# A change to a kernel

A Trainium2 kernel in raw Bass. Each change is traced through the code before it is run; then its result is given, and at the end why.

## The inputs

The reference program's inputs, by name, type and shape:

~~~text
L0_attn_u: float32 [8, 1024, 128]
L0_attn_Win: float32 [128, 128]
L0_attn_b_in: float32 [128]
L0_attn_Wg: float32 [128, 128]
L0_attn_bg: float32 [128]
L0_attn_Wout: float32 [128, 128]
L0_attn_bout: float32 [128]
L0_attn_convw: float32 [128, 3]
L0_attn_convb: float32 [128]
L0_attn_A: float32 [128, 16]
L0_attn_Wb: float32 [128, 16]
L0_attn_bb: float32 [16]
L0_attn_Wc: float32 [128, 16]
L0_attn_bc: float32 [16]
L0_attn_Wdt: float32 [128, 128]
L0_attn_bdt: float32 [128]
L0_ffn_Wg: float32 [8, 128]
L0_ffn_W1: float32 [8, 341, 128]
L0_ffn_W2: float32 [8, 341, 128]
L0_ffn_W3: float32 [8, 128, 341]
~~~

## The kernel

This version passes the check below. Parts that the changes do not touch are left out, as marked.

~~~python
from contextlib import ExitStack
import concourse.bass as bass
from concourse import mybir
F32 = mybir.dt.float32
F32R = mybir.dt.float32r
ALU = mybir.AluOpType
ACT = mybir.ActivationFunctionType
AX = mybir.AxisListType
P = 128
EXP_LN = "natural_log_exp_and_others"
HALF = 512
I32 = mybir.dt.int32
U32 = mybir.dt.uint32
LAG = 3
RING = 4
PAIR = 2
def wait(eng, sem, value):
    if not isinstance(value, int) or value > 0:
        eng.wait_ge(sem, value)
def build(nc, u, Win, b_in, Wg, bg, Wout, bout, convw, convb, A, Wb, bb, Wc, bc, Wdt, bdt,
          Wgate, W1, W2, W3, out):
    B, T, D = u.shape
    N = A.shape[1]
    NT = T // P
    E, H, _ = W1.shape
    HC = -(-H // P)
    HP = HC * P
    assert E == NT and E * H % 2 == 0
    group_of = [0] * 5 + [1] * (B - 5)
    tokens = [group_of.count(g) * T for g in range(2)]
# ... lines 31 to 33 left out
    slots = [-(-((2 * t + E * (P - 1)) // P) // RING) * RING for t in tokens]
    first_slot = [0, slots[0]]
    S = sum(slots)
    assert D == P and T == 2 * HALF and N == 16
    with ExitStack() as ctx:
        def sb(name, shape, dt=F32):
            return ctx.enter_context(nc.sbuf_tensor(name, shape, dt))
# ... lines 41 to 48 left out
        raw = sb("raw", [P, 2 * RB + E * HC, D])
# ... lines 50 to 52 left out
        x1_row = [sb(f"x1_row{i}", [P, NT, D]) for i in range(2)]
# ... lines 54 to 61 left out
        slot_expert = sb("slot_expert", [1, S], I32)
        slot_from = sb("slot_from", [1, S], I32)
# ... lines 64 to 72 left out
        def sb(name, shape, dt=F32):
            return own.enter_context(nc.sbuf_tensor(name, shape, dt))
        win = sb("win", [P, D])
        wg = sb("wg", [P, D])
        wdt = sb("wdt", [P, D])
        wout = sb("wout", [P, D])
# ... lines 79 to 86 left out
        bout_r = sb("bout_r", [1, HALF])
        ones_r = sb("ones_r", [1, P])
        pick = sb("pick", [4 * N, 2 * N, P], F32R)
        u_in = sb("u_in", [P, NT, D])
        u_res = sb("u_res", [P, NT, D])
# ... lines 92 to 103 left out
        state = sb("state", [P, RING, T])
        c_all = sb("c_all", [P, PAIR, T])
        prod = sb("prod", [P, RING, T])
        yz = sb("yz", [P, T])
        res = sb("res", [P, NT, D])
        x1_t = yz
        wgate_t = sb("wgate_t", [P, E])
        wgate = sb("wgate", [E, D])
        before = sb("before", [P, P])
# ... lines 113 to 115 left out
        logit2 = sb("logit2", [P, E, NT])
        top1 = sb("top1", [P, E, NT])
        top2 = sb("top2", [P, E, NT])
        chosen = sb("chosen", [P, E, NT])
        rank = sb("rank", [P, E, NT])
        part = sb("part", [P, E, NT])
        best = sb("best", [P, NT])
        place_f = sb("place_f", [P, 2, NT])
        best2 = sb("best2", [P, NT])
        index = sb("index", [P, NT])
        running = sb("running", [P, E * NT + 1])
        count = sb("count", [P, E])
        offset = sb("offset", [P, E])
        lane = sb("lane", [P, 1])
        SM = max(slots)
        slot_no = sb("slot_no", [1, SM])
        n_tiles = sb("n_tiles", [P, E])
        n_tiles_i = sb("n_tiles_i", [P, E], I32)
        done_at = sb("done_at", [P, E])
        passed = sb("passed", [1, SM, E])
        t_expert = sb("t_expert", [1, SM])
        t_tile = sb("t_tile", [1, SM])
        t_used = sb("t_used", [1, SM])
        ones_e = sb("ones_e", [P, E])
        own.close()
        def sb(name, shape, dt=F32):
            return ctx.enter_context(nc.sbuf_tensor(name, shape, dt))
# ... lines 143 to 149 stand in the diff
        x_hi = sb("x_hi", [P, 2, P], F32R)
        x_lo = sb("x_lo", [P, 2, P], F32R)
        act1 = sb("act1", [P, 2, H])
        hid = sb("hid", [P, 2, HP])
        hid_hi = sb("hid_hi", [P, HP], F32R)
        hid_lo = sb("hid_lo", [P, HP], F32R)
        y_slot = sb("y_slot", [P, RING, D])
        y_place = sb("y_place", [P, 2, B * NT], U32)
        y_sum = y_slot[:, 0:2, 0:B * NT]
        x1_rows = nc.dram_tensor("x1_rows", (B * T, D), F32, kind="Internal").ap()
        x_sorted = nc.dram_tensor("x_sorted", (tiles * P, D), F32, kind="Internal").ap()
        y_sorted = nc.dram_tensor("y_sorted", (S * P, D), F32, kind="Internal").ap()
        ps_b = ps("ps_b", [P, T])
        ps_c = ps("ps_c", [P, T])
        ps_y = ps("ps_y", [P, T])
        ps_s = ps("ps_s", [P, T])
        w_loaded = sem("w_loaded")
        const_ready = sem("const_ready")
        pick_ready = sem("pick_ready")
        u_loaded, ures_loaded = sem("u_loaded"), sem("ures_loaded")
        raw_loaded = sem("raw_loaded")
        x1_saved = [sem("x1_saved0"), sem("x1_saved1")]
        x1t_in, x1t_ready = sem("x1t_in"), sem("x1t_ready")
        logit_in, logit_ready = sem("logit_in"), sem("logit_ready")
        count_ready, rank_in, rank_drained = sem("count_ready"), sem("rank_in"), sem("rank_drained")
        place_ready, route_step = sem("place_ready"), sem("route_step")
        scattered = [[sem(f"scattered{g}{i}") for i in range(2)] for g in range(2)]
# ... lines 177 to 179 left out
        prep_in, prep_hi, prep_lo = sem("prep_in"), sem("prep_hi"), sem("prep_lo")
        result_step, y_place_ready = sem("result_step"), sem("y_place_ready")
        gap_exp, gate_step = sem("gap_exp"), sem("gate_step")
        xs_loaded = [sem(f"xs_loaded{i}") for i in range(RING)]
        xt_in, xhi_ready, xlo_ready = sem("xt_in"), sem("xhi_ready"), sem("xlo_ready")
        h1_in, h2_in, silu_ready, hid_ready = sem("h1_in"), sem("h2_in"), sem("silu_ready"), sem("hid_ready")
        ht_in, hthi_ready, htlo_ready = sem("ht_in"), sem("hthi_ready"), sem("htlo_ready")
        yo_in, ys_ready = sem("yo_in"), sem("ys_ready")
        y_saved = [sem(f"y_saved{i}") for i in range(RING)]
# ... lines 189 to 200 left out
        c_ready, prod_ready, y_added = sem("c_ready"), sem("prod_ready"), sem("y_added")
        yz_ready, out_in, res_ready = sem("yz_ready"), sem("out_in"), sem("res_ready")
        stats_ready, agg_part, lnv_ready, rstd_ready, x1_ready = sem("stats_ready"), sem("agg_part"), sem("lnv_ready"), sem("rstd_ready"), sem("x1_ready")
        out_stored = sem("out_stored")
        u_v = u.rearrange("b (n p) d -> b p n d", p=P)
        out_v = out.rearrange("b (n p) d -> b p n d", p=P)
        x1_v = x1_rows.rearrange("(b n p) d -> b p n d", p=P, n=NT)
        col = lambda v: v.rearrange("(p o) -> p o", o=1)
        row = lambda v: v.rearrange("(o p) -> o p", o=1)
        weight_loads = (
            [(win[:], Win), (b_in_c[:], col(b_in)), (wg[:], Wg), (bg_c[:], col(bg)), (cw[:], convw), (cb[:], col(convb)),
             (wdt[:], Wdt), (bdt_c[:], col(bdt)), (a_dn[:], A), (wout[:], Wout)]
            + [(wbc[:, k * N:(k + 1) * N], (Wb, Wc)[k % 2]) for k in range(4)]
            + [(bbc_c[k * N:(k + 1) * N, :], col((bb, bc)[k % 2])) for k in range(4)]
            + [(wgate[:], Wgate)]
            + [(bout_r[:, k * D:(k + 1) * D], row(bout)) for k in range(4)])
        CONSTANTS = 22
        ROUTE = 21
        TABLE = 16
        MIX = 6
        WEIGHTS = 16 * len(weight_loads)
        block = ctx.enter_context(nc.Block())
        def rows(eng, body):
            body(0, 0, first=True, last=False)
            body(1, 1, first=False, last=False)
            with eng.Fori(0, 2) as pair:
                body(pair * 2 + 2, 0, first=False, last=False)
# ... lines 228 to 244 stand in the diff
        ps_h1 = ps_b[:, 0:HE]
# ... lines 246 to 252 stand in the diff
        def _(sp):
            sp.dma_start(u_in[:], u_v[0]).then_inc(u_loaded, 16)
            for dst, src in weight_loads:
                sp.dma_start(dst, src).then_inc(w_loaded, 16)
            def body(b, par, first, last):
                if not last:
                    wait(sp, ut_in, b + 1)
                    sp.dma_start(u_in[:], u_v[b + 1]).then_inc(u_loaded, 16)
                wait(sp, res_ready, b)
                sp.dma_start(u_res[:], u_v[b]).then_inc(ures_loaded, 16)
                if first:
                    for raw, w in ((raw1, W1), (raw2, W2)):
                        flat = w.rearrange("e h d -> (e h) d")
                        full = E * H // P
                        sp.dma_start(raw[:, 0:full, :], flat[0:full * P].rearrange("(k p) d -> p k d", p=P)).then_inc(raw_loaded, 16)
                        sp.dma_start(raw[0:E * H - full * P, full, :], flat[full * P:]).then_inc(raw_loaded, 16)
                    sp.dma_start(raw3[:, :, 0:H], W3.rearrange("e d h -> d e h")).then_inc(raw_loaded, 16)
                else:
                    if not isinstance(b, int) or b >= 2:
                        wait(sp, x1_saved[par], (b - par) * 8)
                    wait(sp, x1_ready, b)
                    sp.dma_start(x1_v[b - 1], x1_row[1 - par][:]).then_inc(x1_saved[1 - par], 16)
            rows(sp, body)
            sp.wait_ge(x1_ready, B)
            sp.dma_start(x1_v[B - 1], x1_row[1][:]).then_inc(x1_saved[1], 16)
            def load_slot(s, r):
                if not isinstance(s, int) or s >= RING:
                    wait(sp, xt_in, s - RING + 1)
                tile = sp.value_load(slot_from[0:1, bass.ds(s, 1)], min_val=0, max_val=tiles - 1)
                sp.dma_start(x_slot[:, r, :], x_sorted[bass.ds(tile * P, P)]).then_inc(xs_loaded[r], 16)
# ... lines 283 to 287 left out
            for r in range(RING):
# ... lines 289 to 292 left out
            with sp.Fori(1, slots[0] // RING) as i:
                for r in range(RING):
                    load_slot(i * RING + r, r)
# ... lines 296 to 299 left out
            with sp.Fori(slots[0] // RING, S // RING) as i:
                for r in range(RING):
                    load_slot(i * RING + r, r)
# ... lines 303 to 307 left out
        def _(pool):
# ... lines 309 to 316 left out
            nc.gpsimd.memset(raw3[:, :, H:HP], 0.0).then_inc(const_ready, 1)
# ... lines 318 to 323 left out
            for part in range(2):
                nc.gpsimd.affine_select(out=stage, in_=stage, compare_op=ALU.not_equal, fill=1.0,
                                        base=-2 * N * part, pattern=[[-1, 2 * N], [0, P]],
                                        channel_multiplier=1).then_inc(const_ready, 1)
                pool.wait_ge(const_ready, 13 + part)
# ... lines 329 to 338 left out
            def scatter(b, par, j):
                for k in range(2):
                    nc.gpsimd.indirect_dma_start(x_sorted[:, :], bass.IndirectOffsetOnAxis(place[par][:, k, j:j + 1], 0),
                                                 x1_row[par][:, j, :], None).then_inc(scattered[group(b)][par], 16)
            def pad(g, e):
                if e == 0:
                    pool.wait_ge(table_ready, g + 1)
                nc.gpsimd.indirect_dma_start(x_sorted[:, :], bass.IndirectOffsetOnAxis(pad_place[g][:, e:e + 1], 0),
                                             zeros[:], None).then_inc(padded[g], 16)
            def body(b, par, first, last):
                past = not isinstance(b, int) or b >= 2
                for n in range(N):
# ... lines 351 to 353 left out
                    if past and n == N - 1:
                        turn = b // 2 if isinstance(b, int) and b < 7 else (1 if isinstance(b, int) else None)
                        if turn is None:
                            wait(pool, scattered[0][par], (b - par) * (8 * 2 * NT))
                        else:
                            pool.wait_ge(scattered[group(b - 2)][par], turn * 16 * 2 * NT)
# ... lines 360 to 363 left out
                    if not first or n >= RING:
                        wait(pool, y_added, g - RING + 1)
                    nc.gpsimd.tensor_tensor(prod[:, n % RING, :], state[:, n % RING, :], c_all[:, n % PAIR, :],
# ... lines 367 to 369 left out
                    if last and n >= NT:
# ... lines 371 to 378 left out
            for b in range(B):
                if b == 0:
                    pool.wait_ge(y_place_ready, 2)
                    pool.wait_ge(ys_ready, slots[0] + RING)
                if b == group_of.count(0):
                    for r in range(RING):
                        pool.wait_ge(y_saved[r], 16 * S // RING)
                done = y_sorted[0:slots[0] * P, :] if group_of[b] == 0 else y_sorted[:, :]
                for j in range(b * NT, (b + 1) * NT):
                    for k in range(2):
                        nc.gpsimd.indirect_dma_start(y_got[k][:, j, :], None, done,
                                                     bass.IndirectOffsetOnAxis(y_place[:, k, j:j + 1], 0)).then_inc(y_gathered[b], 16)
        @block.tensor
        def _(pe):
            def halves(dst, lhs, rhs, start=True, stop=True):
                for h in range(2):
                    s = slice(h * HALF, (h + 1) * HALF)
                    ins = nc.tensor.matmul(dst[:, s], lhs, rhs[:, s], start=start, stop=stop)
                return ins
            def transpose_u(b):
                wait(pe, u_loaded, (b + 1) * 16)
                for j in range(NT):
                    ins = nc.tensor.transpose(ps_s[:, j * P:(j + 1) * P], u_in[:, j, :], ident[:])
                ins.then_inc(ut_in, 1)
            def project_x(b):
                wait(pe, ut_ready, b + 1)
                halves(ps_s, win[:], u_t).then_inc(x_in, 1)
            def project_z(b):
                wait(pe, xpad_ready, b + 1)
                halves(ps_s, wg[:], u_t).then_inc(z_in, 1)
            def project_dt(b):
                wait(pe, xs_ready, b + 1)
                wait(pe, z_ready, b + 1)
                halves(ps_s, wdt[:], xs).then_inc(dt_in, 1)
            def project_bc(b):
                wait(pe, dtabs_ready, b + 1)
                wait(pe, dtrelu_ready, b + 1)
                halves(ps_s[0:4 * N], wbc[:], xs).then_inc(bc_in, 1)
            def project_out(b):
                wait(pe, yz_ready, b + 1)
                for h in range(2):
                    nc.tensor.matmul(ps_s[:, h * HALF:(h + 1) * HALF], ones_r[:], bout_r[:], start=True, stop=True)
                for j in range(NT):
                    ins = nc.tensor.matmul(ps_s[:, j * P:(j + 1) * P], yz[:, j * P:(j + 1) * P], wout[:],
                                           start=False, stop=True, skip_group_check=True)
                ins.then_inc(out_in, 1)
            def add_state(b, n):
# ... lines 426 to 428 left out
                halves(ps_y, ident[:], prod[:, n % RING, :], start=n == 0, stop=n == N - 1).then_inc(y_added, 1)
# ... lines 430 to 437 left out
            def transpose_x1(b, par):
                wait(pe, x1_ready, b + 1)
                for j in range(NT):
                    ins = nc.tensor.transpose(ps_s[:, j * P:(j + 1) * P], x1_row[par][:, j, :], ident[:])
                ins.then_inc(x1t_in, 1)
            def route_logits(b):
                wait(pe, x1t_ready, b + 1)
                for j in range(NT):
                    ins = nc.tensor.matmul(ps_s[:, j * E:(j + 1) * E], x1_t[:, j * P:(j + 1) * P], wgate_t[:],
                                           start=True, stop=True)
                ins.then_inc(logit_in, 1)
            def rank_tokens(b):
                wait(pe, count_ready, b + 1)
                nc.tensor.matmul(ps_s[:, 0:E], before[:], count[:], start=True, stop=True)
                nc.tensor.matmul(ps_s[:, E:2 * E], ones[:], count[:], start=True, stop=True).then_inc(rank_in, 1)
# ... lines 453 to 461 left out
            def body(b, par, first, last):
                for n in range(N):
# ... lines 464 to 468 left out
                    if n == LAG + 1 and not first:
                        if isinstance(b, int) and b == 1:
# ... lines 471 to 474 left out
                    if n == LAG + 6 and not first:
                        wait(pe, res_ready, b)
                        if not last:
# ... lines 478 to 481 left out
                    if n == LAG + 11 and not first:
                        if last:
# ... lines 484 to 487 left out
                    if not last:
# ... lines 489 to 496 left out
                        if n == LAG + 4:
                            project_z(b + 1)
                        if n == LAG + 8:
                            if not first:
                                wait(pe, logit_ready, b)
                            project_dt(b + 1)
                        if n == LAG + 9:
                            project_bc(b + 1)
            rows(pe, body)
            for n in range(N - LAG, N):
                add_state(B - 1, n)
            pe.wait_ge(rank_drained, B - 1)
            project_out(B - 1)
            pe.wait_ge(res_ready, B)
            transpose_x1(B - 1, 1)
            route_logits(B - 1)
            pe.wait_ge(logit_ready, B)
            rank_tokens(B - 1)
            pe.wait_ge(raw_loaded, 16 * 5)
            for i, (kind, cols, width, _) in enumerate(preps):
                if i >= 2:
                    pe.wait_ge(prep_lo, i - 1)
                for c in range(0, width, P):
                    if kind == 3:
                        src, n = raw3.rearrange("d e h -> d (e h)")[:, cols + c:cols + c + P], P
                    else:
                        n = min(P, width - c)
# ... lines 524 to 578 stand in the diff
                wait(act, ut_in, b + 1)
                wait(act, z_in, b)
                nc.scalar.copy(u_t[:], ps_s[:]).then_inc(ut_ready, 1)
            def evacuate_x(b):
                wait(act, x_in, b + 1)
                wait(act, conv_ready, b)
                nc.scalar.activation(x_pad[:, 1:T + 1], ps_s[:], ACT.Identity, bias=b_in_c[:]).then_inc(xpad_ready, 1)
            def silu_z(b, par):
                wait(act, z_in, b + 1)
                wait(act, yz_ready, b - 1)
                nc.scalar.activation(z[par][:], ps_s[:], ACT.Silu, bias=bg_c[:]).then_inc(z_ready, 1)
            def silu_x(b):
                wait(act, conv_ready, b + 1)
                nc.scalar.activation(xs[:], xs[:], ACT.Silu).then_inc(xs_ready, 1)
                act.preload_act_table_set(EXP_LN)
            def abs_dt(b):
                wait(act, dt_in, b + 1)
                wait(act, dt_ready, b)
                nc.scalar.activation(dt_abs[:], ps_s[:], ACT.Abs, bias=bdt_c[:]).then_inc(dtabs_ready, 1)
            def relu_dt(b):
                wait(act, dt_ready, b)
                nc.scalar.activation(dt_relu[:], ps_s[:], ACT.Relu, bias=bdt_c[:]).then_inc(dtrelu_ready, 1)
            def exp_dt(b):
                wait(act, dtabs_ready, b + 1)
                nc.scalar.activation(dt_abs[:], dt_abs[:], ACT.Exp, scale=-1.0).then_inc(dtexp_ready, 1)
            def ln_dt(b):
                wait(act, dtexp_ready, b + 1)
                nc.scalar.activation(dt_abs[:], dt_abs[:], ACT.Ln, bias=1.0).then_inc(dtln_ready, 1)
            def evacuate_bc(b):
                wait(act, bc_in, b + 1)
                wait(act, bclo_ready, b)
                nc.scalar.activation(bc_val[:], ps_s[0:4 * N, :], ACT.Identity, bias=bbc_c[:]).then_inc(bcval_ready, 1)
            def round_bc(b, par):
                wait(act, bcval_ready, b + 1)
                wait(act, bC_ready, (b - 1) * N)
                nc.scalar.copy(bc_split[par][:], bc_val[:]).then_inc(bchi_ready, 1)
# ... lines 615 to 620 left out
            def evacuate_x1(b):
                wait(act, x1t_in, b + 1)
                wait(act, logit_in, b)
                nc.scalar.copy(x1_t[:], ps_s[:]).then_inc(x1t_ready, 1)
# ... lines 625 to 628 left out
            nc.scalar.copy(wgate_t[:], ps_y[:, 0:E]).then_inc(wgate_ready, 1)
# ... lines 630 to 633 left out
            nc.scalar.copy(pick[:], prod[0:4 * N, :, :].rearrange("q a (r m) -> q (a r) m", m=P)).then_inc(pick_ready, 1)
# ... lines 635 to 640 left out
            def body(b, par, first, last):
                for n in range(N):
# ... lines 643 to 652 left out
                    nc.scalar.copy(c_all[:, n % PAIR, :], ps_c[:]).then_inc(c_ready, 1)
                    if not first:
                        if n == LAG + 3:
                            row_ln(b - 1)
                        if n == LAG + 4:
                            row_rstd(b - 1)
                        if n == LAG + 6:
                            evacuate_x1(b - 1)
                    if not last:
                        if n == LAG + 2:
                            evacuate_u(b + 1)
                        if n == LAG + 3:
                            evacuate_x(b + 1)
                        if n == LAG + 5:
                            silu_z(b + 1, 1 - par)
                            silu_x(b + 1)
                        if n == LAG + 8:
                            abs_dt(b + 1)
                            relu_dt(b + 1)
                        if n == LAG + 9:
                            evacuate_bc(b + 1)
                            exp_dt(b + 1)
                        if n == LAG + 10:
                            round_bc(b + 1, 1 - par)
                            ln_dt(b + 1)
            rows(act, body)
            row_ln(B - 1)
            row_rstd(B - 1)
            evacuate_x1(B - 1)
            act.wait_ge(route_step, B * ROUTE)
# ... lines 683 to 702 stand in the diff
                act.dma_start(y_sorted[bass.ds(s * P, P)], y_slot[:, r, :]).then_inc(y_saved[r], 16)
# ... lines 704 to 710 stand in the diff
                if not last:
                    round_x(s + 1, (r + 1) % 2)
                if not isinstance(s, int) or s >= 2:
                    save_slot(s - 2, (r - 2) % RING)
            all_slots(act, slot)
            round_hidden(S - 1)
            for s in (S - 2, S - 1):
                save_slot(s, s % RING)
            act.preload_act_table_set(EXP_LN)
            for b in range(B):
                act.wait_ge(mix_step, MIX * (b + 1))
                nc.scalar.activation(lnv[:], var[:], ACT.Ln, bias=eps_c[:], scale=1.0 / P).then_inc(mix_ln, 1)
                act.wait_ge(mix_ln, b + 1)
                if b:
                    act.wait_ge(mix_ready, b)
                nc.scalar.activation(rstd[:], lnv[:], ACT.Exp, scale=-0.5).then_inc(mix_rstd, 1)
        @block.vector
        def _(dve):
            def conv(b):
                wait(dve, xpad_ready, b + 1)
                wait(dve, dtx_ready, b)
                wait(dve, bc_in, b)
                nc.vector.tensor_scalar(xs[:], x_pad[:, 0:T], cw[:, 0:1], cb[:], ALU.mult, ALU.add).then_inc(conv_part, 1)
                wait(dve, conv_part, 2 * b + 1)
                nc.vector.scalar_tensor_tensor(out=xs[:], in0=x_pad[:, 1:T + 1], scalar=cw[:, 1:2], in1=xs[:],
                                               op0=ALU.mult, op1=ALU.add).then_inc(conv_part, 1)
                wait(dve, conv_part, 2 * b + 2)
                nc.vector.scalar_tensor_tensor(out=xs[:], in0=x_pad[:, 2:T + 2], scalar=cw[:, 2:3], in1=xs[:],
                                               op0=ALU.mult, op1=ALU.add).then_inc(conv_ready, 1)
            def sum_dt(b, par):
# ... lines 741 to 744 left out
                nc.vector.tensor_tensor(dt[par][:], dt_relu[:], dt_abs[:], ALU.add).then_inc(dt_ready, 1)
# ... lines 746 to 749 left out
            def low_bc(b, par):
                wait(dve, bchi_ready, b + 1)
                lo = slice(2 * N, 4 * N)
                nc.vector.tensor_tensor(bc_split[par][lo, :], bc_val[lo, :], bc_split[par][lo, :].bitcast(F32),
                                        ALU.subtract).then_inc(bclo_ready, 1)
            def drive_of(b, par, n):
# ... lines 756 to 759 left out
                if not isinstance(g, int) or g >= PAIR:
                    wait(dve, state_ready, g - PAIR + 1)
                nc.vector.tensor_tensor(drive[:, n % PAIR, :], dtx[par][:], ps_b[:], ALU.mult).then_inc(drive_ready, 1)
            def scan(b, n):
# ... lines 764 to 766 left out
                if not isinstance(g, int) or g >= RING:
                    wait(dve, prod_ready, g - RING + 1)
                nc.vector.tensor_tensor_scan(state[:, n % RING, :], decay[:, n % PAIR, :], drive[:, n % PAIR, :], 0.0,
                                             ALU.mult, ALU.add).then_inc(state_ready, 1)
# ... lines 771 to 775 left out
            def residual(b, par):
                wait(dve, out_in, b + 1)
                wait(dve, ures_loaded, (b + 1) * 16)
                nc.vector.tensor_tensor(res[:].rearrange("p n d -> p (n d)"), ps_s[:],
                                        u_res[:].rearrange("p n d -> p (n d)"), ALU.add).then_inc(res_ready, 1)
                wait(dve, res_ready, b + 1)
                for j in range(NT):
                    ins = nc.vector.bn_stats(stats[:, j, :], res[:, j, :])
                ins.then_inc(stats_ready, 1)
            def aggregate(b):
                wait(dve, stats_ready, b + 1)
                nc.vector.tensor_tensor(mean[:], stats[:, :, 1], stats[:, :, 4], ALU.add)
                nc.vector.tensor_tensor(dif[:], stats[:, :, 1], stats[:, :, 4], ALU.subtract)
                nc.vector.tensor_tensor(sq[:], stats[:, :, 2], stats[:, :, 5], ALU.add).then_inc(agg_part, 1)
# ... lines 790 to 793 left out
                nc.vector.scalar_tensor_tensor(out=var[:], in0=dif[:], scalar=P / 4.0, in1=sq[:],
                                               op0=ALU.mult, op1=ALU.add).then_inc(agg_part, 1)
            def normalise(b, par):
                wait(dve, rstd_ready, b + 1)
                wait(dve, prod_ready, (b + 1) * N)
                for j in range(NT):
                    ins = nc.vector.tensor_scalar(x1_row[par][:, j, :], res[:, j, :], mean[:, j:j + 1], rstd[:, j:j + 1],
                                                  ALU.subtract, ALU.mult)
                ins.then_inc(x1_ready, 1)
# ... lines 803 to 806 left out
            def choose(b):
                k = [0]
                def link(ins):
                    k[0] += 1
                    ins.then_inc(route_step, 1)
                    wait(dve, route_step, b * ROUTE + k[0])
                wait(dve, logit_in, b + 1)
                ins = nc.vector.tensor_copy(logit[:], ps_s[:, 0:E * NT].rearrange("p (j e) -> p e j", e=E))
                ins.then_inc(logit_ready, 1)
                wait(dve, logit_ready, b + 1)
                def pick_top(values, top, dst):
                    link(nc.vector.tensor_reduce(dst[:], by_tile(values), AX.X, ALU.max))
                    link(nc.vector.tensor_tensor(top[:], values[:], each_expert(dst), ALU.is_equal))
                    link(nc.vector.tensor_tensor(top[:], top[:], first_high[:], ALU.mult))
                    link(nc.vector.tensor_reduce(index[:], by_tile(top), AX.X, ALU.max))
                    link(nc.vector.tensor_tensor(top[:], first_high[:], each_expert(index), ALU.is_equal))
                pick_top(logit, top1, best)
                link(nc.vector.scalar_tensor_tensor(out=flat(logit2), in0=flat(top1), scalar=-3.0e38, in1=flat(logit),
                                                    op0=ALU.mult, op1=ALU.add))
                pick_top(logit2, top2, best2)
                nc.vector.tensor_tensor(gap[:, bass.ds(b * NT, NT)], best2[:], best[:], ALU.subtract)
                link(nc.vector.tensor_tensor(chosen[:], top1[:], top2[:], ALU.add))
                link(nc.vector.tensor_tensor_scan(running[:, 1:], ones[:, 0:E * NT], flat(chosen), 0.0, ALU.mult, ALU.add))
                nc.vector.tensor_tensor(count[:], running[:, NT::NT], running[:, 0:E * NT:NT], ALU.subtract).then_inc(count_ready, 1)
                assert k[0] == ROUTE - 8
            def locate(b, par):
                g = group(b)
                k = [ROUTE - 8]
                def link(ins):
                    k[0] += 1
                    ins.then_inc(route_step, 1)
# ... lines 838 to 841 left out
                link(nc.vector.tensor_tensor(offset[:], offset[:], ps_s[:, 0:E], ALU.add))
                nc.vector.tensor_tensor(base[g][:], base[g][:], ps_s[:, E:2 * E], ALU.add).then_inc(rank_drained, 1)
                link(nc.vector.tensor_tensor(flat(rank), running[:, 1:], flat(chosen), ALU.subtract))
                link(nc.vector.tensor_tensor(rank[:], rank[:], each_tile(offset), ALU.add))
                for i, top in enumerate((top1, top2)):
                    link(nc.vector.tensor_tensor(part[:], top[:], rank[:], ALU.mult))
                    link(nc.vector.tensor_reduce(place_f[:, i, :], by_tile(part), AX.X, ALU.add))
                nc.vector.tensor_copy(place[par][:], place_f[:])
                nc.vector.tensor_copy(places[:, :, bass.ds(b * NT, NT)], place_f[:]).then_inc(place_ready, 1)
                assert k[0] == ROUTE
            def tables(g):
                n, o, k = slots[g], first_slot[g], [g * TABLE]
                def link(ins):
                    k[0] += 1
                    ins.then_inc(table_step, 1)
                    dve.wait_ge(table_step, k[0])
                number, one = slot_no[:, 0:n], slice(0, 1)
                by_slot = lambda t: t[one, :].unsqueeze(1).broadcast_to([1, n, E])
                dve.wait_ge(rank_drained, 5 if g == 0 else B)
                link(nc.vector.tensor_tensor(pad_place[g][:], base[g][:], lane[:].broadcast_to([P, E]), ALU.add))
                link(nc.vector.tensor_tensor(n_tiles[:], base[g][:], base_from[g][:], ALU.subtract))
                link(nc.vector.tensor_scalar(n_tiles_i[:], n_tiles[:], float(P - 1), None, ALU.add))
                link(nc.vector.tensor_scalar(n_tiles_i[:], n_tiles_i[:], 7, None, ALU.logical_shift_right))
                link(nc.vector.tensor_copy(n_tiles[:], n_tiles_i[:]))
                link(nc.vector.tensor_tensor_scan(done_at[:], ones_e[:], n_tiles[:], 0.0, ALU.mult, ALU.add))
                link(nc.vector.tensor_scalar(skip[g][:], n_tiles[:], -1.0, float(region[g] // P), ALU.mult, ALU.add))
                link(nc.vector.tensor_tensor(passed[:, 0:n, :], number.unsqueeze(2).broadcast_to([1, n, E]), by_slot(done_at), ALU.is_ge))
                link(nc.vector.tensor_reduce(t_expert[:, 0:n], passed[:, 0:n, :], AX.X, ALU.add))
                link(nc.vector.tensor_tensor(passed[:, 0:n, :], passed[:, 0:n, :], by_slot(skip[g]), ALU.mult))
                link(nc.vector.tensor_reduce(t_tile[:, 0:n], passed[:, 0:n, :], AX.X, ALU.add))
                link(nc.vector.tensor_scalar(t_used[:, 0:n], number, done_at[one, E - 1:E], None, ALU.is_lt))
                link(nc.vector.tensor_tensor(slot_expert[:, o:o + n], t_expert[:, 0:n], t_used[:, 0:n], ALU.mult))
                link(nc.vector.scalar_tensor_tensor(out=t_tile[:, 0:n], in0=t_tile[:, 0:n], scalar=float(first_tile[g]), in1=number,
                                                    op0=ALU.add, op1=ALU.add))
                link(nc.vector.scalar_tensor_tensor(out=t_tile[:, 0:n], in0=t_tile[:, 0:n], scalar=-float(first_tile[g]),
                                                    in1=t_used[:, 0:n], op0=ALU.add, op1=ALU.mult))
                link(nc.vector.tensor_scalar(slot_from[:, o:o + n], t_tile[:, 0:n], float(first_tile[g]), None, ALU.add))
                assert k[0] == (g + 1) * TABLE
                nc.vector.tensor_copy(t_tile[:, 0:1], number[:, 0:1]).then_inc(table_ready, 1)
            def find_results():
                step = [0]
                def link(ins):
                    step[0] += 1
                    ins.then_inc(result_step, 1)
                    dve.wait_ge(result_step, step[0])
                dve.wait_ge(table_ready, 2)
                for g in range(2):
# ... lines 889 to 894 left out
                    link(nc.vector.tensor_scalar(total, mine, -float(region[g]), None, ALU.add))
                    link(nc.vector.tensor_tensor(gaps, total.unsqueeze(3).broadcast_to([P, 2, n // 2, E]), spread(base_from[g]), ALU.is_ge))
                    link(nc.vector.tensor_tensor(gaps, gaps, spread(skip[g]), ALU.mult))
                    link(nc.vector.tensor_reduce(total, gaps, AX.X, ALU.add))
                    link(nc.vector.scalar_tensor_tensor(out=total, in0=total, scalar=-float(P), in1=mine, op0=ALU.mult, op1=ALU.add))
                    nc.vector.tensor_scalar(y_place[:, :, first:first + n // 2], total,
                                            float((first_slot[g] - first_tile[g]) * P), None, ALU.add).then_inc(y_place_ready, 1)
# ... lines 902 to 907 left out
            def body(b, par, first, last):
                for n in range(N):
# ... lines 910 to 914 left out
                    if not first:
# ... lines 916 to 926 left out
                        if isinstance(b, int) and b == 6 and n == LAG + 6:
                            tables(0)
                    if not last:
                        if n == LAG + 4:
                            conv(b + 1)
                        if n == LAG + 11:
                            sum_dt(b + 1, 1 - par)
                            low_bc(b + 1, 1 - par)
                        if n == LAG + 12:
                            mul_dtx(b + 1, 1 - par)
            rows(dve, body)
            scan(B - 1, N - 1)
            gate_y(B - 1, 1)
            residual(B - 1, 1)
            aggregate(B - 1)
            normalise(B - 1, 1)
            choose(B - 1)
            locate(B - 1, 1)
            tables(1)
            find_results()
            dve.wait_ge(gap_exp, 1)
            nc.vector.tensor_scalar(gate1[:], gate2[:], 1.0, None, ALU.add).then_inc(gate_step, 1)
            dve.wait_ge(gate_step, 1)
            nc.vector.reciprocal(gate1[:], gate1[:]).then_inc(gate_step, 1)
            dve.wait_ge(gate_step, 2)
            nc.vector.tensor_tensor(gate2[:], gate2[:], gate1[:], ALU.mult)
# ... lines 953 to 960 stand in the diff
            def low_x(s, p):
                wait(dve, xhi_ready, s + 1)
                nc.vector.tensor_tensor(x_lo[:, p, :], ps_xt, x_hi[:, p, :].bitcast(F32), ALU.subtract).then_inc(xlo_ready, 1)
            def multiply(s, p):
                wait(dve, silu_ready, s + 1)
                wait(dve, h2_in, s + 1)
                nc.vector.tensor_tensor(hid[:, p, 0:H], act1[:, p, :], ps_h2[:, 0:H], ALU.mult).then_inc(hid_ready, 1)
            def low_hidden(s):
                wait(dve, hthi_ready, s + 1)
                nc.vector.tensor_tensor(hid_lo[:], ps_ht, hid_hi[:].bitcast(F32), ALU.subtract).then_inc(htlo_ready, 1)
# ... lines 971 to 979 stand in the diff
                if not last:
                    low_x(s + 1, (r + 1) % 2)
                if not first:
                    evacuate_y(s - 1, (r - 1) % RING, turn - (1 if r == 0 else 0))
            all_slots(dve, slot)
            low_hidden(S - 1)
            evacuate_y(S - 1, (S - 1) % RING, S // RING - 1)
            dve.wait_ge(x1_loaded, 16)
            def mix(b):
                at = MIX * b
                dve.wait_ge(y_gathered[b], 16 * 2 * NT)
                if b:
                    dve.wait_ge(mix_ln, b)
                for k, gate in enumerate((gate1, gate2)):
                    for j in range(b * NT, (b + 1) * NT):
                        ins = nc.vector.scalar_tensor_tensor(out=x1[:, j, :], in0=y_got[k][:, j, :], scalar=gate[:, j:j + 1],
                                                             in1=x1[:, j, :], op0=ALU.mult, op1=ALU.add)
                    ins.then_inc(mix_step, 1)
                    dve.wait_ge(mix_step, at + k + 1)
                for j in range(NT):
                    ins = nc.vector.bn_stats(stats[:, j, :], x1[:, b * NT + j, :])
                ins.then_inc(mix_step, 1)
            def mix_statistics(b):
                at = MIX * b + 3
                dve.wait_ge(mix_step, at)
                wait(dve, mix_ready, b)
                nc.vector.tensor_tensor(mean[:], stats[:, :, 1], stats[:, :, 4], ALU.add)
                nc.vector.tensor_tensor(dif[:], stats[:, :, 1], stats[:, :, 4], ALU.subtract)
                nc.vector.tensor_tensor(sq[:], stats[:, :, 2], stats[:, :, 5], ALU.add).then_inc(mix_step, 1)
                dve.wait_ge(mix_step, at + 1)
                nc.vector.tensor_scalar(mean[:], mean[:], 0.5, None, ALU.mult)
                nc.vector.tensor_tensor(dif[:], dif[:], dif[:], ALU.mult).then_inc(mix_step, 1)
                dve.wait_ge(mix_step, at + 2)
                nc.vector.scalar_tensor_tensor(out=var[:], in0=dif[:], scalar=P / 4.0, in1=sq[:],
                                               op0=ALU.mult, op1=ALU.add).then_inc(mix_step, 1)
            def mix_normalise(b):
                dve.wait_ge(mix_rstd, b + 1)
                for j in range(NT):
                    ins = nc.vector.tensor_scalar(x1[:, b * NT + j, :], x1[:, b * NT + j, :], mean[:, j:j + 1], rstd[:, j:j + 1],
                                                  ALU.subtract, ALU.mult)
                ins.then_inc(mix_ready, 1)
# ... lines 1021 to 1029 left out
def kernel(**inputs):
# ... lines 1031 to 1036 left out
    for name in _INS:
        a = _np.ascontiguousarray(inputs[name])
        arrays[f"in_{name}_dram"] = a
        args.append(nc.dram_tensor(f"in_{name}_dram", a.shape, _mybir.dt.from_np(a.dtype), kind="ExternalInput").ap())
    args.append(nc.dram_tensor("out_0_dram", (8, 1024, 128), _mybir.dt.float32, kind="ExternalOutput").ap())
# ... lines 1042 to 1044 left out
~~~

## The check

Each version is built for the chip and then run in the instruction-level simulator with its race detector on. The run must end, and the outputs must be finite and agree with the reference within bounds. A version can fail by a data race, a semaphore race, a deadlock, NaN or inf, wrong values, a read of memory that it has not written, or a refusal by the build. The simulator fills memory that was never written with NaN and refuses most reads of bytes that still belong to an earlier tile.

## Change 1, to the kernel above

~~~diff
--- before.py
+++ after.py
@@ -143,7 +143,7 @@
         EH = E * H + 2
         w1 = [sb(f"w1_{i}", [P, EH], F32R) for i in ("hi", "lo")]
         w2 = [sb(f"w2_{i}", [P, EH], F32R) for i in ("hi", "lo")]
-        w3 = [sb(f"w3_{i}", [P, E * HP], F32R) for i in ("hi", "lo")]
+        w3 = sb("w3", [P, E * HC, 2, P], F32R)
         x1 = sb("x1", [P, B * NT, D])
         y_got = [sb("y_got", [P, B * NT, D]), raw[:, 0:B * NT, :]]
         x_slot = sb("x_slot", [P, RING, D])
@@ -228,17 +228,27 @@
                 body(pair * 2 + 3, 1, first=False, last=False)
             body(6, 0, first=False, last=False)
             body(7, 1, first=False, last=True)
-        def all_slots(eng, slot):
+        def all_slots(eng, slot, begin=lambda first, count: None):
+            begin(0, RING + 1)
             for s in range(RING + 1):
-                slot(s, s % RING, s // RING, first=s == 0, last=False)
+                slot(s, s % RING, s // RING, s, first=s == 0, last=False)
             with eng.Fori(0, S // RING - 2) as i:
+                begin(i * RING + RING, RING + 1)
                 for k in range(1, RING + 1):
-                    slot(i * RING + (RING + k), k % RING, i + (1 + k // RING), first=False, last=False)
+                    slot(i * RING + (RING + k), k % RING, i + (1 + k // RING), k, first=False, last=False)
+            begin(S - RING, RING)
             for s in range(S - RING + 1, S):
-                slot(s, s % RING, s // RING, first=False, last=s == S - 1)
+                slot(s, s % RING, s // RING, s - (S - RING), first=False, last=s == S - 1)
         preps = ([(1, c, min(HALF, E * H - c), w1) for c in range(0, E * H, HALF)]
                  + [(2, c, min(HALF, E * H - c), w2) for c in range(0, E * H, HALF)]
-                 + [(3, c, HALF, w3) for c in range(0, E * HP, HALF)])
+                 + [(3, c, HALF, None) for c in range(0, E * HP, HALF)])
+        def prep_part(i, part):
+            kind, cols, width, dst = preps[i]
+            if kind == 3:
+                return w3[:, cols // P:(cols + width) // P, part, :]
+            return dst[part][:, cols:cols + width]
+        def prep_shape(i, t):
+            return t.rearrange("p (k m) -> p k m", m=P) if preps[i][0] == 3 else t
         def prep_bank(i):
             return ps_y[:, (i % 2) * HALF:(i % 2 + 1) * HALF]
         HE = H + H % 2
@@ -246,7 +256,7 @@
         ps_h2 = ps_b[:, HALF:HALF + HE]
         ps_ht = ps_c[:, 0:HP]
         ps_xt = ps_s[:, 0:P]
-        ps_yo = ps_s[:, HALF:HALF + D]
+        ps_yo = ps_s[:, HALF:HALF + 2 * D]
         def group(b):
             return group_of[b] if isinstance(b, int) else 0
         @block.sync
@@ -524,55 +534,53 @@
                         src = (raw1, raw2)[kind - 1][0:n, (cols + c) // P, :]
                     ins = nc.tensor.transpose(prep_bank(i)[:, c:c + n], src, ident[0:src.shape[0], 0:src.shape[0]])
                 ins.then_inc(prep_in, 1)
-            def expert_of(s):
-                return pe.value_load(slot_expert[0:1, bass.ds(s, 1)], min_val=0, max_val=E - 1)
+            expert = []
+            def load_experts(first, count):
+                expert[:] = nc.values_load_multi_w_load_instructions(
+                    slot_expert[0:1, bass.ds(first, count)], [mybir.EngineType.PE], min_val=0, max_val=E - 1,
+                    skip_runtime_bounds_check_because="tables() takes an expert below E or the first")[1]
             def three(dst, a_hi, a_lo, b_hi, b_lo, start=True, stop=True):
                 nc.tensor.matmul(dst, a_hi, b_hi, start=start, stop=False)
                 nc.tensor.matmul(dst, a_hi, b_lo, start=False, stop=False)
                 return nc.tensor.matmul(dst, a_lo, b_hi, start=False, stop=stop)
             def turn_x(s, r, turn):
                 wait(pe, xs_loaded[r], (turn + 1) * 16)
-                wait(pe, xlo_ready, s)
                 nc.tensor.transpose(ps_xt, x_slot[:, r, :], ident[:]).then_inc(xt_in, 1)
-            def hidden(s, p, nxt):
-                e = expert_of(s)
+            def hidden(s, p, e, nxt):
                 wait(pe, xlo_ready, s + 1)
-                wait(pe, silu_ready, s)
                 cut = bass.ds(e * H, H + H % 2)
                 three(ps_h1, x_hi[:, p, :], x_lo[:, p, :], w1[0][:, cut], w1[1][:, cut]).then_inc(h1_in, 1)
                 if nxt is not None:
                     turn_x(*nxt)
-                wait(pe, hid_ready, s)
                 three(ps_h2, x_hi[:, p, :], x_lo[:, p, :], w2[0][:, cut], w2[1][:, cut]).then_inc(h2_in, 1)
             def turn_hidden(s, p):
                 wait(pe, hid_ready, s + 1)
-                wait(pe, htlo_ready, s)
                 for c in range(HC):
                     ins = nc.tensor.transpose(ps_ht[:, c * P:(c + 1) * P], hid[:, p, c * P:(c + 1) * P], ident[:])
                 ins.then_inc(ht_in, 1)
-            def out_rows(s):
-                e = expert_of(s)
+            def out_rows(s, e):
+                wait(pe, hthi_ready, s + 1)
+                chunk = lambda c, both: w3.rearrange("p k i m -> p (k i m)")[:, bass.ds(e * (2 * HP) + 2 * P * c, P * (1 + both))]
+                for c in range(HC):
+                    nc.tensor.matmul(ps_yo, hid_hi[:, c * P:(c + 1) * P], chunk(c, True), start=c == 0, stop=c == HC - 1)
                 wait(pe, htlo_ready, s + 1)
-                wait(pe, ys_ready, s)
                 for c in range(HC):
-                    rows_ = slice(c * P, (c + 1) * P)
-                    cut = bass.ds(e * HP + c * P, P)
-                    ins = three(ps_yo, hid_hi[:, rows_], hid_lo[:, rows_], w3[0][:, cut], w3[1][:, cut],
-                                start=c == 0, stop=c == HC - 1)
+                    ins = nc.tensor.matmul(ps_yo[:, 0:D], hid_lo[:, c * P:(c + 1) * P], chunk(c, False), start=False,
+                                           stop=c == HC - 1, skip_group_check=True)
                 ins.then_inc(yo_in, 1)
             pe.wait_ge(prep_lo, len(preps))
             pe.wait_ge(gate_step, 0 + 3)
             pe.wait_ge(table_ready, 2)
             turn_x(0, 0, 0)
-            def slot(s, r, turn, first, last):
+            def slot(s, r, turn, at, first, last):
                 if not first:
                     turn_hidden(s - 1, (r - 1) % 2)
-                hidden(s, r % 2, None if last else (s + 1, (r + 1) % RING, turn + (r + 1) // RING))
+                hidden(s, r % 2, expert[at], None if last else (s + 1, (r + 1) % RING, turn + (r + 1) // RING))
                 if not first:
-                    out_rows(s - 1)
-            all_slots(pe, slot)
+                    out_rows(s - 1, expert[at - 1])
+            all_slots(pe, slot, load_experts)
             turn_hidden(S - 1, (S - 1) % 2)
-            out_rows(S - 1)
+            out_rows(S - 1, expert[RING - 1])
         @block.scalar
         def _(act):
             def evacuate_u(b):
@@ -683,20 +691,15 @@
             nc.scalar.activation(gate2[:], gap[:], ACT.Exp).then_inc(gap_exp, 1)
             for i, (kind, cols, width, dst) in enumerate(preps):
                 act.wait_ge(prep_in, i + 1)
-                nc.scalar.copy(dst[0][:, cols:cols + width], prep_bank(i)[:, 0:width]).then_inc(prep_hi, 1)
+                nc.scalar.copy(prep_part(i, 0), prep_shape(i, prep_bank(i)[:, 0:width])).then_inc(prep_hi, 1)
             def round_x(s, p):
                 wait(act, xt_in, s + 1)
-                if not isinstance(s, int) or s >= 2:
-                    wait(act, h2_in, s - 1)
                 nc.scalar.copy(x_hi[:, p, :], ps_xt).then_inc(xhi_ready, 1)
             def silu_hidden(s, p):
                 wait(act, h1_in, s + 1)
-                if not isinstance(s, int) or s >= 2:
-                    wait(act, hid_ready, s - 1)
                 nc.scalar.activation(act1[:, p, :], ps_h1[:, 0:H], ACT.Silu).then_inc(silu_ready, 1)
             def round_hidden(s):
                 wait(act, ht_in, s + 1)
-                wait(act, yo_in, s)
                 nc.scalar.copy(hid_hi[:], ps_ht).then_inc(hthi_ready, 1)
             def save_slot(s, r):
                 wait(act, ys_ready, s + 1)
@@ -704,7 +707,7 @@
             act.wait_ge(table_ready, 2)
             act.preload_act_table(ACT.Silu)
             round_x(0, 0)
-            def slot(s, r, turn, first, last):
+            def slot(s, r, turn, at, first, last):
                 if not first:
                     round_hidden(s - 1)
                 silu_hidden(s, r % 2)
@@ -953,8 +956,7 @@
             nc.vector.memset(hid[:, :, H:HP], 0.0).then_inc(gate_step, 1)
             for i, (kind, cols, width, dst) in enumerate(preps):
                 dve.wait_ge(prep_hi, i + 1)
-                part_ = slice(cols, cols + width)
-                nc.vector.tensor_tensor(dst[1][:, part_], prep_bank(i)[:, 0:width], dst[0][:, part_].bitcast(F32),
+                nc.vector.tensor_tensor(prep_part(i, 1), prep_shape(i, prep_bank(i)[:, 0:width]), prep_part(i, 0).bitcast(F32),
                                         ALU.subtract).then_inc(prep_lo, 1)
             for w in w1 + w2:
                 nc.vector.memset(w[:, E * H:].bitcast(F32), 0.0)
@@ -971,9 +973,9 @@
             def evacuate_y(s, r, turn):
                 wait(dve, yo_in, s + 1)
                 wait(dve, y_saved[r], turn * 16)
-                nc.vector.tensor_copy(y_slot[:, r, :], ps_yo).then_inc(ys_ready, 1)
+                nc.vector.tensor_reduce(y_slot[:, r, :], ps_yo.rearrange("p (i d) -> p d i", i=2), AX.X, ALU.add).then_inc(ys_ready, 1)
             low_x(0, 0)
-            def slot(s, r, turn, first, last):
+            def slot(s, r, turn, at, first, last):
                 if not first:
                     low_hidden(s - 1)
                 multiply(s, r % 2)
~~~

### Trace

1. Hunks in order.
- `w3` changes from two F32R tensors `[P, E*HP]` to one `[P, E*HC, 2, P]`, with hi and lo chunks interleaved.
- `all_slots` gains `begin` and passes an extra index `at`. `preps` kind 3 carries `None`, and `prep_part` and `prep_shape` are new.
- `ps_yo` grows from D to 2*D columns of `ps_s`, starting at HALF.
- PE: `expert_of` becomes `load_experts`. The waits on `xlo_ready` s in `turn_x`, `silu_ready` and `hid_ready` in `hidden`, `htlo_ready` s in `turn_hidden` and `ys_ready` in `out_rows` go. `out_rows` now waits `hthi_ready`, multiplies, then waits `htlo_ready`.
- ACT: the prep copy uses the helpers. The waits on `h2_in`, `hid_ready` and `yo_in` go.
- DVE: the prep subtract uses the helpers. `evacuate_y` becomes a `tensor_reduce` of two halves.

2. Space and layout of `w3`. Two tensors of E*HP elements become one of E*HC*2*P = 2*E*HP, so bytes per partition are equal. Chunk k = e*HC + c starts at k*2*P = e*2*HP + 2*P*c, which is what `chunk` computes. With `both` true it spans 256 columns, hi then lo; with `both` false it spans the 128 hi columns. The prep for columns `cols..cols+512` writes chunks `cols//P` to `cols//P+4`, part 0 by ACT and part 1 by DVE. PE waits `prep_lo` >= `len(preps)` before any slot. The layout agrees.

3. The arithmetic. hi·hi lands in columns 0:128 of `ps_yo` and hi·lo in 128:256. Then lo·hi accumulates onto 0:128 with `start=False`, whose bits the first matmuls set. The reduce over `p d i` sums both halves. 256 fp32 at column 512 of `ps_s` is 1 KiB at the start of that tensor's second bank, so it fits one bank and does not touch `ps_xt` in the first. The DVE reduce has one PSUM input and an SBUF output, which is legal. The values are right if the order is right.

4. The expert indices. `begin(0, 5)` loads experts 0..4; s = 0..4 uses `expert[s]` and `expert[s-1]`. In the loop at i = 0, `begin(4, 5)` loads 4..8; k = 1 is s = 5 with `expert[1]`, and `out_rows(4)` takes `expert[0]`, slot 4. At the tail `begin(S-4, 4)` loads S-4..S-1; s = S-3 takes index 1, s = S-1 index 3, and the final `out_rows(S-1, expert[RING-1])` index 3. All agree. `table_ready` >= 2 is awaited before these loads. The builder function's body is not printed, so nothing is claimed about it.

5. `turn_x` without `xlo_ready`. Could transpose s+1 overwrite `ps_xt` while `low_x(s)` reads it? It is called inside `hidden(s)`, after `wait(pe, xlo_ready, s + 1)`. That line closes it, and `low_x(s)` in turn waited for `round_x(s)`.

6. `hidden` without `silu_ready` and `hid_ready`. Are `ps_h1` and `ps_h2` of s-1 free? In slot s, `turn_hidden(s-1)` runs first and waits `hid_ready` >= s. `multiply(s-1)` raised that after waiting `silu_ready` >= s. Both readers have finished.

7. `turn_hidden(s)` without `htlo_ready` s. `ps_ht` is last read by `low_hidden(s-1)`. PE ran `out_rows(s-1)` in slot s, which waits `htlo_ready` >= s, before `turn_hidden(s)` in slot s+1. Safe.

8. The ACT removals. `round_x(s)` overwrites `x_hi[s%2]`, read by `hidden(s-2)`; it waits `xt_in` s+1, raised by a transpose that follows those matmuls on PE, and the Trainium skill's TensorE page says matmuls complete in program order. `round_hidden(s)` overwrites `hid_hi`, read by `out_rows(s-1)`; `ht_in` s+1 comes later on PE by the same argument. `silu_hidden(s)` overwrites `act1[s%2]`, read by `multiply(s-2)`; `h1_in` s+1 follows a PE wait on `hid_ready` s. All three hold.

9. `out_rows` without `ys_ready`. Question: what makes the first matmul of `out_rows(s)` into `ps_yo` come after `evacuate_y(s-1)` has read `ps_yo`? Take s = 2.
- DVE slot 2: `low_hidden(1)`, `multiply(2)`, `low_x(3)`, then `evacuate_y(1)`. DVE slot 3: `low_hidden(2)`, `multiply(3)`, and so on.
- PE slot 3: `turn_hidden(2)` waits `hid_ready` >= 3, from `multiply(2)`. `hidden(3)` waits `xlo_ready` >= 4, from `low_x(3)`. `turn_x(4)` waits a load. `out_rows(2)` waits `hthi_ready` >= 3 and then issues `nc.tensor.matmul(ps_yo, ..., start=c == 0, ...)`.
- Both DVE increments come from instructions issued before `evacuate_y(1)`, so they say nothing about its completion.

10. Does `hthi_ready` carry the order? `round_hidden(2)` opens ACT slot 3 and waits `ht_in` >= 3, from PE's `turn_hidden(2)`. The latest save before it, in ACT slot 2, is `save_slot(0)`, which waits `ys_ready` >= 1, that is `evacuate_y(0)`. `save_slot(1)`, which waits `ys_ready` >= 2, comes at the end of ACT slot 3, after `round_hidden(2)`. So ACT knows only of `evacuate_y(0)`.

11. Does `htlo_ready` help? `low_hidden(2)` follows `evacuate_y(1)` on DVE, and PE's `wait(pe, htlo_ready, s + 1)` would cover it; but that wait now stands after the first HC matmuls. In the old text it came before the first matmul, next to `ys_ready`. Now nothing printed orders the start matmuls of slot 2 after the reduce of slot 1. `evacuate_y` can also be held by `wait(dve, y_saved[r], turn * 16)`, a store's completion, from turn 1 on, widening the window.

12. Correction check at s = 1: `evacuate_y(0)` is last in DVE slot 1; PE slot 2 needs `hid_ready` 2 and `xlo_ready` 3, `low_x(2)` precedes `evacuate_y(0)`, and ACT has not saved any slot before `round_hidden(1)`. The gap already exists at the first reuse of `ps_yo`, and repeats at every slot, the last included.

13. Weighing. No wait cycle appears: `hthi_ready` needs only `ht_in`, which PE raised earlier in the slot. The one fault is a PE write against a DVE read of the same bytes and bank of `ps_yo`, unordered by any semaphore chain; the PSUM page says such same-bank access is an error and not arbitrated. A race detector is expected to report it at slot 1 whatever the timing, ahead of any wrong values. The forecast is a data race.

Verdict before the run: it fails with a data race (chance of passing: 6 in 100).

### Result

The version failed with a data race.

~~~text
PsumBankConflict: PSUM bank conflict (core 0): PE WRITE(ps_s) and the earlier DVE READ(ps_s) both use PSUM bank 7, partitions 0-31, and nothing orders them: the earlier instruction is DVE instruction #791 and engine PE is only synchronized with DVE instructions through #790.
Prior Instruction I-6503 : DVE TensorReduce wait:S[yo_in]>=1 out=[dt.float32@y_slot_set:[[512, 128], [1, 128]]] in=[dt.float32@ps_s_set+512:[[1024, 128], [1, 128], [128, 2]]] op=AluOpType.add axis=AxisListType.X  update:S[ys_ready]++1
Current Instruction I-3253 :  PE Matmult out=[dt.float32@ps_s_set+512:[[1024, 128], [1, 256]]] in=[dt.float32r@w3_set:R[PE_tmp_3251][[6144, 128], [1, 256]], dt.float32r@hid_hi_set:[[384, 128], [1, 128]]] start_tensor_calc=True stop_tensor_calc=False tile_size=(128, 128) tile_position=(0, 0) 
~~~

## Trying a fix

Step 12 found it. DVE #791, the reduce with `yo_in` >= 1, is `evacuate_y(0)`; PE's `start_tensor_calc=True` matmul, 256 columns at `ps_s+512`, opens `out_rows(1)`. PE knows DVE only through #790. The removed `wait(pe, ys_ready, s)` must return before that matmul.

~~~diff
--- before.py
+++ after.py
@@ -560,4 +560,5 @@
                 ins.then_inc(ht_in, 1)
             def out_rows(s, e):
+                wait(pe, ys_ready, s)
                 wait(pe, hthi_ready, s + 1)
                 chunk = lambda c, both: w3.rearrange("p k i m -> p (k i m)")[:, bass.ds(e * (2 * HP) + 2 * P * c, P * (1 + both))]
~~~

`ys_ready` >= s says `evacuate_y(s - 1)` has finished before `out_rows(s)` writes bank 7. That reduce needs `yo_in` >= s and an old store, both from earlier slots, so no cycle forms; the next increment needs `out_rows(s)` itself. The early hi matmuls, the layout and the other removals stay. The remaining risk is a fault in the looped expert loads or the tail, which the early stop hid; steps 4 to 8 make that small. Chance of passing: 90 in 100.

The patched version passed the check.

The pass confirms that the returned `wait(pe, ys_ready, s)` orders `out_rows(s)` after `evacuate_y(s - 1)`, and that the expert loads and the other removals hold in the simulator; the patched version was not run on a chip. The patch cures the fault. It gives up one removed wait, and with it the overlap of the first HC matmuls with the preceding reduce. Those matmuls can still start before `htlo_ready` reaches s + 1. No other printed place needs mending.

## Why change 1 failed

The deciding rule, from the PSUM page of the Trainium skill: TensorE writing and VectorE reading one bank and quadrant at once raise an error and are not arbitrated. Before the change, `wait(pe, ys_ready, s)` and `wait(pe, htlo_ready, s + 1)` both stood before the first matmul of `out_rows`. A chip would be harmed whenever the two accesses overlap: that page gives status 1004 and wrong reads.

The trace in hindsight. Steps 9 to 12 decided it and hold: step 9 asked what orders the first matmul after the reduce, steps 10 and 11 ruled out `hthi_ready` and the moved `htlo_ready`, and step 12 placed the first reuse at slot 1, as the run did.

Step 4 left the builder's load function open. The failing run stopped too early to test the looped loads; the patched version ran through them and the tail, and passed. It also bears out steps 5 to 8, which found the other removed waits covered.

To carry over. When a wait on a PSUM reader's semaphore is removed as redundant, find another wait, before the first matmul into that bank and quadrant, whose increment is ordered after that reader; one moved below that matmul no longer protects it.
